# State-space mixing, biased attention and two mixture-of-experts passes in one layer

A Trainium2 kernel in raw Bass, and a series of changes to it. Each change is traced through the code, then its result is given.

The kernel keeps the activations `x` in on-chip memory and applies four residual stages, each behind a layer norm: a state-space block, a mixture of experts, attention with relative bias, and a second mixture of experts. Each of the five engines runs its own instruction stream, and semaphores alone order them. The attention stage loops over batches `b`, and inside each over `STEPS` = 64 steps (16 heads of `QT` = 4 query tiles); the tensor engine computes scores, transposes and `pv` products, the vector engine adds bias and normalises, and the scalar engine runs exponentials and evacuates PSUM banks. `values` fills `bank[6]` with 512 columns of `v` at a time, the scalar engine copies the lower half under `a_va`, and the vector engine copies the upper half under `a_vd`. Matrix products that need precision are built by `three` from high and low float32r parts.

## The inputs

The reference program's inputs, by name, type and shape:

~~~text
L0_attn_a_x: float32 [4, 512, 128]
L0_attn_a_log_Lam_real: float32 [64]
L0_attn_a_Lam_imag: float32 [64]
L0_attn_a_B_real: float32 [64, 128]
L0_attn_a_B_imag: float32 [64, 128]
L0_attn_a_C_real: float32 [128, 64]
L0_attn_a_C_imag: float32 [128, 64]
L0_attn_a_D: float32 [128]
L0_attn_a_log_dt: float32 [1]
L0_attn_a_W_out: float32 [128, 128]
L0_attn_a_b_out: float32 [128]
L0_attn_b_Wq: float32 [128, 1024]
L0_attn_b_Wk: float32 [128, 1024]
L0_attn_b_Wv: float32 [128, 1024]
L0_attn_b_Wo: float32 [1024, 128]
L0_attn_b_rel_bias_table: float32 [32, 16]
L0_ffn_router_w: float32 [8, 128]
L0_ffn_w_gate: float32 [8, 128, 256]
L0_ffn_w_up: float32 [8, 128, 256]
L0_ffn_w_down: float32 [8, 256, 128]
~~~

## The kernel

This version passes the check below. Parts that the changes do not touch are left out, as marked.

~~~python
import math
from contextlib import ExitStack
import concourse.bass as bass
from concourse import mybir
import numpy as np
F32 = mybir.dt.float32
F32R = mybir.dt.float32r
U32 = mybir.dt.uint32
ACT = mybir.ActivationFunctionType
ALU = mybir.AluOpType
P = 128
BANK = 512
MAGIC = 1.5 * 2.0**23
GRID = 1.5 * 2.0**10
TWO_PI_1 = 6.28125
TWO_PI_2 = float(np.float32(round((2 * math.pi - TWO_PI_1) * 2**20) / 2**20))
TWO_PI_3 = float(2 * math.pi - TWO_PI_1 - TWO_PI_2)
PI_BELOW = 3.1415925
LN_EPS = 1e-5
GATE_EPS = 1e-10
NEG_START = 3.0e38
def build(nc, t, out):
    B, S, D = t["x"].shape
    N = t["lam_re"].shape[0]
    E, _, FH = t["w_gate"].shape
    NB, H = t["table"].shape
    DK = t["Wq"].shape[1] // H
    TILES = B * S // P
    QT = S // P
    CH = TILES // QT
    PAIRS = H // 2
    STEPS = H * QT
    MT = FH // P
    EW = 2 * FH + MT * D
    BAND = S + (QT - 1) * P
    assert D == P and 2 * N == P and 2 * DK == P and S == BANK and MT == 2 and CH == B
    with ExitStack() as ctx:
        def sem(name):
            return ctx.enter_context(nc.semaphore(name))
        def sb_in(stack, name, shape, dt=F32):
            return stack.enter_context(nc.sbuf_tensor(name, shape, dt))
        def sb(name, shape, dt=F32):
            return sb_in(ctx, name, shape, dt)
        bank = [ctx.enter_context(nc.psum_tensor(f"bank{i}", [P, BANK], F32)) for i in range(8)]
# ... lines 45 to 65 left out
        with ExitStack() as st:
# ... lines 67 to 72 left out
            wqT = sb_in(st, "wqT", [P, PAIRS, P])
            wkT = sb_in(st, "wkT", [P, PAIRS, P])
            af = sb_in(st, "qk_f32", [P, H, P])
            rw = sb_in(st, "rw_sb", [E, D])
# ... lines 77 to 106 left out
        with ExitStack() as st:
# ... lines 108 to 118 left out
            gcol = sb_in(st, "gate_col", [P, 2, TILES])
            silu = sb_in(st, "silu", [P, MT, BANK])
            hid = sb_in(st, "hid", [P, MT, BANK])
            hid_hi = sb_in(st, "hid_hi", [P, 2, MT, BANK], F32R)
            hid_lo = sb_in(st, "hid_lo", [P, 2, MT, BANK], F32R)
        with ExitStack() as st:
            th = sb_in(st, "t_hi", [P, 2, S], F32R)
            tl = sb_in(st, "t_lo", [P, 2, S], F32R)
            probT = sb_in(st, "probT", [P, 2, 2, QT, S])
            oT = sb_in(st, "oT", [P, PAIRS, S])
            v = sb_in(st, "v", [P, QT, H * DK])
            xbh = sb_in(st, "xb_hi", [P, S], F32R)
# ... lines 131 to 135 left out
            flat = xn[:, :, :].rearrange("p n d -> p (n d)")
            negs = [flat[:, i * BANK:(i + 1) * BANK] for i in range(2)]
            prob = [flat[:, (2 + i) * BANK:(3 + i) * BANK] for i in range(2)] + [prob_own[:, i, :] for i in range(2)]
        bias_dram = nc.dram_tensor("bias_rows", (H, 2 * BANK), F32, kind="Internal").ap()
        x_in = [sem(f"x_in{c}") for c in range(CH)]
        ld_small = sem("ld_small")
        ld_attn = sem("ld_attn")
# ... lines 143 to 158 left out
        def ln_sems(k):
            return {n: sem(f"ln{k}_{n}") for n in ("dve", "sd", "xn", "t", "hi", "lo")}
        LN = [ln_sems(k) for k in range(4)]
        def moe_sems(k):
            names = ("lg", "rt", "ex", "ld0", "ld1", "sp", "w", "g", "u", "sg", "mul", "hi", "hl", "d", "acc", "gc")
            return {n: sem(f"moe{k}_{n}") for n in names}
        MOE = [moe_sems(k) for k in range(2)]
# ... lines 166 to 174 left out
        a_ev = sem("a_ev")
        a_pv = sem("a_pv")
        a_o = sem("a_o")
        a_xb = sem("a_xb")
        a_vp = sem("a_vp")
        a_va = sem("a_va")
        a_vd = sem("a_vd")
        a_wo = sem("a_wo")
        a_x = sem("a_x")
        s_out = sem("s_out")
        def three(pe, dst, lh, ll, rh, rl, start=True, stop=True):
            nc.tensor.matmul(dst, lh, rh, start=start, stop=False)
            nc.tensor.matmul(dst, lh, rl, start=False, stop=False)
            return nc.tensor.matmul(dst, ll, rh, start=False, stop=stop)
        def ln_vector(dve, k, ready):
            q, n_done = LN[k], [0]
            def link(ins):
                n_done[0] += 1
                ins.then_inc(q["dve"], 1)
                dve.wait_ge(q["dve"], n_done[0])
            for n in range(TILES):
                if n % QT == 0:
                    ready(n // QT)
                last = nc.vector.bn_stats(stats[:, n, :], x[:, n, :])
            link(last)
            for n in range(TILES):
                last = nc.vector.bn_aggr(mv[:, n, :], stats[:, n, :])
            link(last)
            link(nc.vector.tensor_scalar(var[:, :], mv[:, :, 1], LN_EPS, None, ALU.add))
            dve.wait_ge(q["sd"], 1)
            link(nc.vector.reciprocal(rstd[:, :], sd[:, :]))
            link(nc.vector.tensor_tensor(newt[:, :], rstd[:, :], rstd[:, :], ALU.mult))
            link(nc.vector.tensor_tensor(newt[:, :], newt[:, :], var[:, :], ALU.mult))
            link(nc.vector.tensor_scalar(newt[:, :], newt[:, :], -0.5, 1.5, ALU.mult, ALU.add))
            link(nc.vector.tensor_tensor(rstd[:, :], rstd[:, :], newt[:, :], ALU.mult))
            for c in range(CH):
                for n in range(c * QT, (c + 1) * QT):
                    last = nc.vector.tensor_scalar(xn[:, n, :], x[:, n, :], mv[:, n, 0:1], rstd[:, n:n + 1],
                                                   ALU.subtract, ALU.mult)
                last.then_inc(q["xn"], 1)
            for c in range(CH):
                dve.wait_ge(q["hi"], c + 1)
                sl = slice(c * BANK, (c + 1) * BANK)
                nc.vector.tensor_tensor(xl[:, sl], bank[6 + c % 2][:, :], xh[:, sl].bitcast(F32),
                                        ALU.subtract).then_inc(q["lo"], 1)
        def ln_scalar(act, k):
            q = LN[k]
            act.wait_ge(q["dve"], 3)
            nc.scalar.activation(sd[:, :], var[:, :], ACT.Sqrt).then_inc(q["sd"], 1)
            for c in range(CH):
                act.wait_ge(q["t"], c + 1)
                nc.scalar.copy(xh[:, c * BANK:(c + 1) * BANK], bank[6 + c % 2][:, :]).then_inc(q["hi"], 1)
        def ln_tensor(pe, k):
            q = LN[k]
            for c in range(CH):
                pe.wait_ge(q["xn"], c + 1)
                if c >= 2:
                    pe.wait_ge(q["lo"], c - 1)
                for j in range(QT):
                    last = nc.tensor.transpose(bank[6 + c % 2][:, j * P:(j + 1) * P], xn[:, c * QT + j, :], ident[:, :])
                last.then_inc(q["t"], 1)
        def moe_tensor(pe, k):
            q = MOE[k]
            pe.wait_ge(LN[2 * k + 1]["lo"], CH)
            for n in range(TILES):
                tok = slice(n * P, (n + 1) * P)
                last = three(pe, bank[4][:, n * E:(n + 1) * E], xh[:, tok], xl[:, tok], rwh[:, :], rwl[:, :])
            last.then_inc(q["lg"], 1)
            def gate_up(i, j, first):
                s, par, c = 8 * i + j, j // CH, j % CH
                tok = slice(c * BANK, (c + 1) * BANK)
                if c == 0:
                    pe.wait_ge(q["w"], 2 * i + par + 1)
                for m in range(MT):
                    if not (first and j == 0):
                        pe.wait_ge(q["mul"], 2 * s - 1 + m)
                    for w, name in ((0, "g"), (1, "u")):
                        col = slice(w * FH + m * P, w * FH + (m + 1) * P)
                        three(pe, bank[2 * m + w][:, :], w_hi[:, par, col], w_lo[:, par, col], xh[:, tok],
                              xl[:, tok]).then_inc(q[name], 1)
            def down(i, j, first):
                s, jj = 8 * i + j - 1, (j - 1) % 8
                par, buf = jj // CH, jj % 2
                pe.wait_ge(q["hl"], 2 * s + 2)
                if not (first and j <= 2):
                    pe.wait_ge(q["acc"], s - 1)
                elif j == 1:
                    pe.wait_ge(q["rt"], 1)
                for n in range(QT):
# ... lines 264 to 270 left out
            def body(i, first):
                for j in range(8):
                    gate_up(i, j, first)
                    if not (first and j == 0):
                        down(i, j, first)
            body(0, True)
# ... lines 277 to 279 left out
        def moe_scalar(act, k):
            q = MOE[k]
            act.wait_ge(q["rt"], 2)
            nc.scalar.activation(gw[:, :, :], top[:, :, 0:2], ACT.Exp, scale=-1.0).then_inc(q["ex"], 1)
            def body(i, first):
                for j in range(8):
                    s, buf = 8 * i + j, j % 2
                    for m in range(MT):
                        act.wait_ge(q["g"], 2 * s + m + 1)
                        if not (first and j == 0):
                            act.wait_ge(q["mul"], 2 * s - 1 + m)
                        nc.scalar.activation(silu[:, m, :], bank[2 * m][:, :], ACT.Silu).then_inc(q["sg"], 1)
                    for m in range(MT):
                        act.wait_ge(q["mul"], 2 * s + m + 1)
                        if not (first and j < 2):
                            act.wait_ge(q["d"], s - 1)
                        nc.scalar.copy(hid_hi[:, buf, m, :], hid[:, m, :]).then_inc(q["hi"], 1)
# ... lines 297 to 299 left out
        def moe_vector(dve, k):
            q = MOE[k]
            n_done = [0]
            def link(ins):
                n_done[0] += 1
                ins.then_inc(q["rt"], 1)
                dve.wait_ge(q["rt"], n_done[0])
# ... lines 307 to 332 left out
            def hidden(i, j, first):
                s, buf = 8 * i + j, j % 2
                if j % CH == 0:
                    if not first:
                        dve.wait_ge(q["acc"], 4 * (2 * i + j // CH) - 4)
                    nc.vector.tensor_copy(gcol[:, j // CH, :], gates[:, :, 2 * i + j // CH]).then_inc(q["gc"], 1)
                for m in range(MT):
                    dve.wait_ge(q["sg"], 2 * s + m + 1)
                    dve.wait_ge(q["u"], 2 * s + m + 1)
                    if not (first and j == 0):
                        dve.wait_ge(q["hl"], 2 * s - 1 + m)
                    nc.vector.tensor_tensor(hid[:, m, :], silu[:, m, :], bank[2 * m + 1][:, :],
                                            ALU.mult).then_inc(q["mul"], 1)
                for m in range(MT):
                    dve.wait_ge(q["hi"], 2 * s + m + 1)
                    if not (first and j < 2):
                        dve.wait_ge(q["d"], s - 1)
                    nc.vector.tensor_tensor(hid_lo[:, buf, m, :], hid[:, m, :], hid_hi[:, buf, m, :].bitcast(F32),
                                            ALU.subtract).then_inc(q["hl"], 1)
            def accumulate(i, j, first):
                s, jj = 8 * i + j - 1, (j - 1) % 8
                dve.wait_ge(q["d"], s + 1)
                dve.wait_ge(q["gc"], 2 * i + (1 if j > CH else 0) + (1 if j > 0 else 0))
                if not (first and j <= CH):
                    dve.wait_ge(q["acc"], s - 3)
                for n in range(QT):
                    tile = (jj % CH) * QT + n
                    last = nc.vector.scalar_tensor_tensor(
                        out=x[:, tile, :], in0=bank[4 + jj % 2][:, n * P:(n + 1) * P],
                        scalar=gcol[:, jj // CH, tile:tile + 1], in1=x[:, tile, :], op0=ALU.mult, op1=ALU.add)
                last.then_inc(q["acc"], 1)
            def body(i, first):
                for j in range(8):
                    hidden(i, j, first)
                    if not (first and j == 0):
                        accumulate(i, j, first)
            body(0, True)
# ... lines 370 to 372 left out
        def moe_sync(sp, k):
            q = MOE[k]
            def load(e, par, i, first):
                if not first:
                    sp.wait_ge(q["w"], 2 * i + par - 1)
                ld = q["ld0"] if par == 0 else q["ld1"]
                sp.dma_start(w_raw[:, par, 0:FH], t["w_gate"][e]).then_inc(ld, 16)
                sp.dma_start(w_raw[:, par, FH:2 * FH], t["w_up"][e]).then_inc(ld, 16)
                sp.dma_start(w_raw[:, par, 2 * FH:EW].rearrange("p (m d) -> p m d", m=MT),
                             t["w_down"][e].rearrange("(m p) d -> p m d", p=P)).then_inc(ld, 16)
            for par in range(2):
                load(par, par, 0, True)
            with sp.Fori(1, E // 2) as i:
                for par in range(2):
                    load(2 * i + par, par, i, False)
        def moe_pool(pool, k):
            q = MOE[k]
            def split(i, par, first):
                pool.wait_ge(q["ld0"] if par == 0 else q["ld1"], 48 * i + 48)
                if not first:
                    pool.wait_ge(q["d"], 8 * i + 4 * par - 4)
                nc.gpsimd.tensor_tensor(w_hi[:, par, :], w_raw[:, par, :], ones[:, :].to_broadcast([P, EW]),
                                        ALU.mult).then_inc(q["sp"], 1)
                pool.wait_ge(q["sp"], 2 * i + par + 1)
                nc.gpsimd.tensor_tensor(w_lo[:, par, :], w_raw[:, par, :], w_hi[:, par, :].bitcast(F32),
                                        ALU.subtract).then_inc(q["w"], 1)
            for par in range(2):
                split(0, par, True)
            with pool.Fori(1, E // 2) as i:
                for par in range(2):
                    split(i, par, False)
        def first_batch(b):
            return isinstance(b, int) and b == 0
        LAG = 3
        PV_LAG = 8 + LAG
        def at_tensor(pe):
            pe.wait_ge(LN[2]["lo"], CH)
            def head_t(b, h):
                tok = bass.ds(b * S, S)
                if not (first_batch(b) and h == 0):
                    pe.wait_ge(a_lo, b * H + h)
                three(pe, bank[4][:, :], ah[:, h, :], al[:, h, :], xh[:, tok], xl[:, tok]).then_inc(a_q, 1)
            def scores(b, s):
                h, qt, buf = s // QT, s % QT, s % 2
                tok = bass.ds(b * S, S)
                if qt == 0:
                    pe.wait_ge(a_lo, b * H + h + 1)
                if not (first_batch(b) and s < 2):
                    pe.wait_ge(a_m, b * STEPS + s - 1)
                q = slice(qt * P, (qt + 1) * P)
                three(pe, bank[buf][:, :], th[:, h % 2, q], tl[:, h % 2, q], xh[:, tok], xl[:, tok]).then_inc(a_s, 1)
            def transposes(b, s):
                pe.wait_ge(a_n, b * STEPS + s + 1)
                if not (first_batch(b) and s < 2):
                    pe.wait_ge(a_ev, b * STEPS + s - 1)
                for j in range(QT):
                    last = nc.tensor.transpose(bank[2 + s % 2][:, j * P:(j + 1) * P],
                                               prob[s % 4][:, j * P:(j + 1) * P], ident[:, :])
                last.then_inc(a_t, 1)
            def pv(b, g, i):
                half, kt = i // QT, i % QT
                if i == 0:
                    pe.wait_ge(a_ev, b * STEPS + 8 * g + 8)
                    if not (first_batch(b) and g < 2):
                        pe.wait_ge(a_o, b * PAIRS + g - 1)
                if g == 0 and half == 0:
                    pe.wait_ge(a_va, b * QT + kt + 1)
                    pe.wait_ge(a_vd, b * QT + kt + 1)
                if g == 1 and i == 0 and not first_batch(b):
                    pe.wait_ge(a_x, b)
                q = slice(half * 2 * P, (half + 1) * 2 * P)
                for r in range(2):
                    h = 2 * g + r
                    last = nc.tensor.matmul(bank[5 + 2 * (g % 2)][r * DK:(r + 1) * DK, q],
                                            v[:, kt, h * DK:(h + 1) * DK], probT[:, g % 2, r, kt, q],
                                            start=(kt == 0), stop=(kt == QT - 1))
                last.then_inc(a_pv, 1)
            def values(b, kt, r):
                if kt == 0 and r == 0:
                    pe.wait_ge(a_xb, 32 * b + 32)
                if r == 1:
                    pe.wait_ge(a_va, b * QT + kt + 1)
                elif not (first_batch(b) and kt == 0):
                    pe.wait_ge(a_vd, b * QT + kt)
                tok, col = slice(kt * P, (kt + 1) * P), slice(r * BANK, (r + 1) * BANK)
                three(pe, bank[6][:, :], xbh[:, tok], xbl[:, tok], wvh[:, col], wvl[:, col]).then_inc(a_vp, 1)
            def project(b, qt):
                if qt == 0:
                    pe.wait_ge(a_o, b * PAIRS + PAIRS)
                for g in range(PAIRS):
                    last = nc.tensor.matmul(bank[7][:, qt * P:(qt + 1) * P], oT[:, g, qt * P:(qt + 1) * P],
                                            wo[:, g, :], start=(g == 0), stop=(g == PAIRS - 1))
                if qt == QT - 1:
                    last.then_inc(a_wo, 1)
            def body(b, first):
                head_t(b, 0)
                for s in range(STEPS):
                    if 7 <= s <= 10:
                        values(b, s - 7, 0)
                    scores(b, s)
                    if s % QT == 1 and s + QT < STEPS:
                        head_t(b, s // QT + 1)
                    if s >= LAG:
                        transposes(b, s - LAG)
                    elif not first:
                        transposes(b - 1, STEPS + s - LAG)
                    g, i = (s - PV_LAG) // 8, (s - PV_LAG) % 8
                    if g >= 0:
                        pv(b, g, i)
                    elif not first:
                        pv(b - 1, PAIRS + g, i)
                    if 7 <= s <= 10:
                        values(b, s - 7, 1)
                    if 12 <= s <= 15 and not first:
                        project(b - 1, s - 12)
            body(0, True)
            with pe.Fori(1, B) as b:
                body(b, False)
            for s in range(STEPS - LAG, STEPS):
                transposes(B - 1, s)
            for s in range(STEPS, STEPS + PV_LAG):
                pv(B - 1, (s - PV_LAG) // 8, (s - PV_LAG) % 8)
            for qt in range(QT):
                project(B - 1, qt)
        def at_vector(dve):
            def low(b, h):
                dve.wait_ge(a_hi, b * H + h + 1)
                nc.vector.tensor_tensor(tl[:, h % 2, :], bank[4][:, :], th[:, h % 2, :].bitcast(F32),
                                        ALU.subtract).then_inc(a_lo, 1)
            def reciprocals(b, s):
                buf = s % 4
                nc.vector.reciprocal(inv[:, buf:buf + 1], total[:, buf:buf + 1]).then_inc(a_r, 1)
            def biased(b, s):
                h, qt, buf = s // QT, s % QT, s % 2
                top_col = BAND - 1 - (QT - 1 - qt) * P
                row_bias = bass.AP(band, h * BAND + top_col, [[H * BAND, P], [-1, S]])
                nc.vector.tensor_tensor_reduce(out=negs[buf], in0=bank[buf][:, :], in1=row_bias,
                                               scale=-1.0, scalar=NEG_START, op0=ALU.add, op1=ALU.min,
                                               accum_out=peak[:, buf:buf + 1]).then_inc(a_m, 1)
            def normalise(b, s):
                buf = s % 4
                dve.wait_ge(a_r, b * STEPS + s + 1)
                nc.vector.tensor_scalar(prob[buf], prob[buf], inv[:, buf:buf + 1], None, ALU.mult).then_inc(a_n, 1)
            def value(b, kt):
                dve.wait_ge(a_vp, b * 2 * QT + 2 * kt + 2)
                if not first_batch(b):
                    dve.wait_ge(a_pv, b * STEPS - 3 + kt)
                nc.vector.tensor_copy(v[:, kt, BANK:2 * BANK], bank[6][:, :]).then_inc(a_vd, 1)
            def residual(b):
                dve.wait_ge(a_wo, b + 1)
                xb = x[:, bass.ds(b * QT, QT), :].rearrange("p n d -> p (n d)")
                nc.vector.tensor_tensor(xb, bank[7][:, :], xb, ALU.add).then_inc(a_x, 1)
            def body(b, first):
                low(b, 0)
                for s in range(STEPS):
                    dve.wait_ge(a_s, b * STEPS + s + 1)
                    if s >= 2 or not first:
                        dve.wait_ge(a_e, b * STEPS + s - 1)
                    behind = (b, s - 2) if s >= 2 else None if first else (b - 1, STEPS + s - 2)
                    if behind:
                        reciprocals(*behind)
                    biased(b, s)
                    if behind:
                        normalise(*behind)
                    if s % QT == 1 and s + QT < STEPS:
                        low(b, s // QT + 1)
                    if 7 <= s <= 10:
                        value(b, s - 7)
                    if s == 16 and not first:
                        residual(b - 1)
            body(0, True)
            with dve.Fori(1, B) as b:
                body(b, False)
            for s in (STEPS - 2, STEPS - 1):
                dve.wait_ge(a_e, (B - 1) * STEPS + s + 1)
                reciprocals(B - 1, s)
                normalise(B - 1, s)
            residual(B - 1)
        def at_scalar(act):
            def high(b, h):
                act.wait_ge(a_q, b * H + h + 1)
                if not (first_batch(b) and h < 2):
                    act.wait_ge(a_s, b * STEPS + QT * (h - 1))
                nc.scalar.copy(th[:, h % 2, :], bank[4][:, :]).then_inc(a_hi, 1)
            def exponentials(b, s):
                buf = s % 2
                act.wait_ge(a_m, b * STEPS + s + 1)
                if not (first_batch(b) and s < 4):
                    act.wait_ge(a_t, b * STEPS + s - 3)
                nc.scalar.activation(prob[s % 4], negs[buf], ACT.Exp, bias=peak[:, buf:buf + 1], scale=-1.0,
                                     accum_out=total[:, s % 4:s % 4 + 1]).then_inc(a_e, 1)
            def evacuate(b, s):
                g, r, qt = s // 8, (s // QT) % 2, s % QT
                act.wait_ge(a_t, b * STEPS + s + 1)
                if s % 8 in (0, 2) and not (first_batch(b) and g < 2):
                    act.wait_ge(a_pv, b * STEPS + 8 * (g - 2) + (8 if s % 8 else 4))
                nc.scalar.copy(probT[:, g % 2, r, :, qt * P:(qt + 1) * P],
                               bank[2 + s % 2][:, :].rearrange("p (k q) -> p k q", k=QT)).then_inc(a_ev, 1)
            def pair_out(b, g):
                act.wait_ge(a_pv, b * STEPS + 8 * g + 8)
                if g == 0 and not first_batch(b):
                    act.wait_ge(a_wo, b)
                nc.scalar.copy(oT[:, g, :], bank[5 + 2 * (g % 2)][:, :]).then_inc(a_o, 1)
            def value(b, kt):
                act.wait_ge(a_vp, b * 2 * QT + 2 * kt + 1)
                if not first_batch(b):
                    act.wait_ge(a_pv, b * STEPS - 3 + kt)
                nc.scalar.copy(v[:, kt, 0:BANK], bank[6][:, :]).then_inc(a_va, 1)
            def body(b, first):
                high(b, 0)
                for s in range(STEPS):
                    g, k = s // 8, s % 8
                    if s >= LAG:
                        evacuate(b, s - LAG)
                    elif not first:
                        evacuate(b - 1, STEPS + s - LAG)
                    exponentials(b, s)
                    if s % QT == 1 and s + QT < STEPS:
                        high(b, s // QT + 1)
                    if k == LAG:
                        if g > 1:
                            pair_out(b, g - 2)
                        elif not first:
                            pair_out(b - 1, PAIRS + g - 2)
                    if 7 <= s <= 10:
                        value(b, s - 7)
            body(0, True)
            with act.Fori(1, B) as b:
                body(b, False)
            for s in range(STEPS - LAG, STEPS):
                evacuate(B - 1, s)
            for g in (PAIRS - 2, PAIRS - 1):
                pair_out(B - 1, g)
        def at_sync(sp):
            def stage(b, first):
                if not first:
                    sp.wait_ge(a_vp, 2 * QT * b)
                sp.dma_start(xbh[:, :].bitcast(F32), xh[:, bass.ds(b * S, S)].bitcast(F32)).then_inc(a_xb, 16)
                sp.dma_start(xbl[:, :].bitcast(F32), xl[:, bass.ds(b * S, S)].bitcast(F32)).then_inc(a_xb, 16)
            sp.wait_ge(LN[2]["lo"], CH)
            stage(0, True)
            with sp.Fori(1, B) as b:
                stage(b, False)
        def first_buffers_free(eng):
            eng.wait_ge(m_x, CH)
            eng.wait_ge(s_pool, 11)
            eng.wait_ge(bias_out, 16)
        block = ctx.enter_context(nc.Block())
        N_SMALL = 16
        @block.sync
        def _(sp):
            xt = t["x"].rearrange("b (n p) d -> p (b n) d", p=P)
            ot = out.rearrange("b (n p) d -> p (b n) d", p=P)
            for c in range(CH):
                sp.dma_start(x[:, c * QT:(c + 1) * QT, :], xt[:, c * QT:(c + 1) * QT, :]).then_inc(x_in[c], 16)
            small = [
# ... lines 629 to 638 left out
            for dst, src in small:
                sp.dma_start(dst, src).then_inc(ld_small, 16)
            for half in range(2):
                rows = slice(half * N, (half + 1) * N)
                sp.dma_start(lam[rows, 0:1], t["lam_re"].unsqueeze(1)).then_inc(ld_small, 16)
                sp.dma_start(lam[rows, 1:2], t["lam_im"].unsqueeze(1)).then_inc(ld_small, 16)
            for dst, src in ((wq[:, :], t["Wq"]), (wk[:, :], t["Wk"]), (wv[:, :], t["Wv"]),
                             (oh[:, :], t["onehot"]), (table[:, :], t["table"]),
                             (wo[:, :, :], t["Wo"].rearrange("(g p) d -> p g d", p=P))):
                sp.dma_start(dst, src).then_inc(ld_attn, 16)
            sp.wait_ge(s_ev, 6)
            sp.dma_start(bias_dram, bias_row[:, :]).then_inc(bias_out, 16)
            sp.wait_ge(bias_out, 16)
            for h in range(H):
                shifted = bass.AP(bias_dram.tensor, h * 2 * BANK, [[1, P], [1, BAND]])
                sp.dma_start(band[:, h, :], shifted).then_inc(ld_band, 16)
            first_buffers_free(sp)
            moe_sync(sp, 0)
            sp.wait_ge(MOE[0]["acc"], E * CH)
            at_sync(sp)
            sp.wait_ge(a_x, B)
            moe_sync(sp, 1)
            for c in range(CH):
                sp.wait_ge(MOE[1]["acc"], (E - 1) * CH + c + 1)
                sp.dma_start(ot[:, c * QT:(c + 1) * QT, :], x[:, c * QT:(c + 1) * QT, :]).then_inc(s_out, 16)
            sp.wait_ge(s_out, 16 * CH)
        LD_SMALL = 16 * 18
        LD_ATTN = 16 * 6
        @block.tensor
        def _(pe):
            pe.wait_ge(ld_small, LD_SMALL)
            nc.tensor.transpose(bank[0][:, 0:P], b_ri[:, :], ident[:, :])
            nc.tensor.transpose(bank[0][:, P:2 * P], b_ir[:, :], ident[:, :])
            nc.tensor.transpose(bank[0][:, 2 * P:3 * P], w_out[:, :], ident[:, :])
            nc.tensor.transpose(bank[0][:, 3 * P:3 * P + E], rw[:, :], ident[0:E, 0:E]).then_inc(s_tp, 1)
            ln_tensor(pe, 0)
# ... lines 675 to 679 left out
            def ssm_in(b):
                tok = slice(b * S, (b + 1) * S)
                pe.wait_ge(LN[0]["lo"], b + 1)
                if b >= 2:
                    pe.wait_ge(m_z, 4 * (b - 1))
                for r in range(2):
                    last = three(pe, bank[2 + 2 * (b % 2) + r][:, :], bTh[:, r, :], bTl[:, r, :], xh[:, tok], xl[:, tok])
                last.then_inc(m_u, 1)
            def ssm_out(b):
                pe.wait_ge(m_zc, b + 1)
                pe.wait_ge(m_zs, b + 1)
                if b >= 2:
                    pe.wait_ge(m_x, b - 1)
                for n in range(QT):
                    dst, tok = bank[6 + b % 2][:, n * P:(n + 1) * P], slice(n * P, (n + 1) * P)
                    xtok = slice((b * QT + n) * P, (b * QT + n + 1) * P)
                    three(pe, dst, xh[:, xtok], xl[:, xtok], wdh[:, :], wdl[:, :], stop=False)
                    nc.tensor.matmul(dst, zc[:, b % 2, tok], mcs[:, 0, :], start=False, stop=False)
                    last = nc.tensor.matmul(dst, zs[:, b % 2, tok], mcs[:, 1, :], start=False, stop=True)
                last.then_inc(m_o, 1)
            ssm_in(0)
            ssm_in(1)
            pe.wait_ge(ld_attn, LD_ATTN)
            for i, (w, half) in enumerate(((wq, 0), (wq, 1), (wk, 0), (wk, 1))):
                dst = bank[i % 2]
                if i < 2:
                    pe.wait_ge(s_dve, 7)
                else:
                    pe.wait_ge(s_ev, i - 1)
                for j in range(4):
                    col = (4 * half + j) * P
                    last = nc.tensor.transpose(dst[:, j * P:(j + 1) * P], w[:, col:col + P], ident[:, :])
                last.then_inc(s_tp, 1)
            for r in range(2):
                pe.wait_ge(s_ev, 3 + r)
                nc.tensor.matmul(bank[r][0:H, :], table[:, :], oh[:, r * BANK:(r + 1) * BANK], start=True,
                                 stop=True).then_inc(s_tp, 1)
            for g in range(4):
# ... lines 718 to 734 left out
        def _(act):
# ... lines 736 to 749 left out
            for r in range(2):
                act.wait_ge(s_tp, 7 + r)
                nc.scalar.copy(bias_row[:, r * BANK:(r + 1) * BANK], bank[r][0:H, :]).then_inc(s_ev, 1)
            for g in range(4):
                act.wait_ge(s_tp, 9 + g)
# ... lines 755 to 763 left out
        def _(pool):
            n_done = [1]
            nc.gpsimd.memset(ones[:, :], 1.0).then_inc(s_pool, 1)
            def split(hi, lo, src):
                nc.gpsimd.tensor_copy(hi, src).then_inc(s_pool, 1)
                n_done[0] += 1
                pool.wait_ge(s_pool, n_done[0])
                nc.gpsimd.tensor_tensor(lo, src, hi.bitcast(F32), ALU.subtract).then_inc(s_pool, 1)
                n_done[0] += 1
# ... lines 773 to 775 left out
            split(rwh[:, :], rwl[:, :], rwT[:, :])
            for c in range(CH):
                pool.wait_ge(LN[0]["xn"], c + 1)
                xc = x[:, c * QT:(c + 1) * QT, :]
# ... lines 780 to 796 left out
        def _(dve):
            n_done = [0]
            def link(ins):
                n_done[0] += 1
                ins.then_inc(s_dve, 1)
                dve.wait_ge(s_dve, n_done[0])
            DT, THETA, M, TURNS, REST, FINE, TMP = 0, 2, 4, 5, 6, 7, 8
            col = lambda i: cols[:, i:i + 1]
            nc.vector.memset(cols[:, 15:16], math.pi / 2)
            dve.wait_ge(s_act, 2)
# ... lines 807 to 819 left out
            link(nc.vector.tensor_scalar(wcT[:, 1, N:P], c_ri[:, 0, :], -1.0, None, ALU.mult))
            ln_vector(dve, 0, lambda c: dve.wait_ge(x_in[c], 16))
            dve.wait_ge(s_tp, 2)
            link(nc.vector.tensor_copy(mcs[:, :, :].rearrange("p r d -> p (r d)"), bank[1][:, 0:2 * D]))
# ... lines 824 to 846 left out
            for b in range(B):
# ... lines 848 to 863 left out
                if b > 0:
                    ssm_residual = b - 1
                    dve.wait_ge(m_o, b)
                    dve.wait_ge(s_bias, CH)
                    xb = x[:, ssm_residual * QT:b * QT, :].rearrange("p n d -> p (n d)")
                    nc.vector.tensor_tensor(xb, bank[6 + ssm_residual % 2][:, :], xb, ALU.add).then_inc(m_x, 1)
            dve.wait_ge(m_o, B)
            xb = x[:, (B - 1) * QT:B * QT, :].rearrange("p n d -> p (n d)")
            nc.vector.tensor_tensor(xb, bank[6 + (B - 1) % 2][:, :], xb, ALU.add).then_inc(m_x, 1)
            ln_vector(dve, 1, lambda c: dve.wait_ge(m_x, c + 1))
            first_buffers_free(dve)
            moe_vector(dve, 0)
            ln_vector(dve, 2, lambda c: dve.wait_ge(MOE[0]["acc"], (E - 1) * CH + c + 1))
            dve.wait_ge(ld_band, 16 * H)
            at_vector(dve)
            ln_vector(dve, 3, lambda c: dve.wait_ge(a_x, c + 1))
            moe_vector(dve, 1)
_NAMES = {
    "x": "L0_attn_a_x", "lam_re": "L0_attn_a_log_Lam_real", "lam_im": "L0_attn_a_Lam_imag",
    "B_real": "L0_attn_a_B_real", "B_imag": "L0_attn_a_B_imag", "C_real": "L0_attn_a_C_real",
    "C_imag": "L0_attn_a_C_imag", "D": "L0_attn_a_D", "log_dt": "L0_attn_a_log_dt",
    "W_out": "L0_attn_a_W_out", "b_out": "L0_attn_a_b_out", "Wq": "L0_attn_b_Wq", "Wk": "L0_attn_b_Wk",
    "Wv": "L0_attn_b_Wv", "Wo": "L0_attn_b_Wo", "table": "L0_attn_b_rel_bias_table",
    "router_w": "L0_ffn_router_w", "w_gate": "L0_ffn_w_gate", "w_up": "L0_ffn_w_up", "w_down": "L0_ffn_w_down",
}
def bucket_onehot(seq, buckets, max_distance=128):
    d = seq - 1 - np.arange(2 * seq - 1)
    half, exact = buckets // 2, buckets // 4
    far = np.log(np.maximum(np.abs(d), 1).astype(np.float32) / np.float32(exact))
    far = far / np.float32(math.log(max_distance / exact)) * np.float32(half - exact)
    far = np.minimum(exact + far.astype(np.int32), half - 1)
    bucket = (d > 0) * half + np.where(np.abs(d) < exact, np.abs(d), far)
    hot = np.zeros((buckets, 2 * seq), np.float32)
    hot[bucket, np.arange(2 * seq - 1)] = 1.0
    return hot
def kernel(**inputs):
# ... lines 900 to 909 left out
    for short, a in arrays.items():
        feeds[f"in_{short}"] = a
        aps[short] = nc.dram_tensor(f"in_{short}", a.shape, mybir.dt.from_np(a.dtype), kind="ExternalInput").ap()
    out = nc.dram_tensor("out_0", arrays["x"].shape, F32, kind="ExternalOutput").ap()
# ... lines 914 to 917 left out
~~~

## The check

Each version is built for the chip and then run in the instruction-level simulator with its race detector on. The run must end, and the outputs must be finite and agree with the reference within bounds. A version can fail by a data race (a PSUM bank conflict among them), a semaphore race, a deadlock, NaN or inf, wrong values, a read of memory that it has not written, or a refusal by the build. The simulator fills memory that was never written with NaN and refuses most reads of bytes that still belong to an earlier tile.

## Change 1, to the kernel above

This one passes the check and is taken as given; a later change starts from it.

~~~diff
--- before.py
+++ after.py
@@ -435,9 +435,10 @@
                     pe.wait_ge(a_ev, b * STEPS + 8 * g + 8)
                     if not (first_batch(b) and g < 2):
                         pe.wait_ge(a_o, b * PAIRS + g - 1)
-                if g == 0 and half == 0:
-                    pe.wait_ge(a_va, b * QT + kt + 1)
-                    pe.wait_ge(a_vd, b * QT + kt + 1)
+                if g == 0 and i == 0:
+                    pe.wait_ge(a_va, b * QT + QT)
+                if g == PAIRS // 2 and i == 0:
+                    pe.wait_ge(a_vd, b * QT + QT)
                 if g == 1 and i == 0 and not first_batch(b):
                     pe.wait_ge(a_x, b)
                 q = slice(half * 2 * P, (half + 1) * 2 * P)
~~~

## Change 2, on top of change 1

This one passes the check and is taken as given; some later changes start from it.

~~~diff
--- before.py
+++ after.py
@@ -405,6 +405,7 @@
             return isinstance(b, int) and b == 0
         LAG = 3
         PV_LAG = 8 + LAG
+        V_STEPS = [[0, 2, 4, 6], [20, 22, 24, 26]]
         def at_tensor(pe):
             pe.wait_ge(LN[2]["lo"], CH)
             def head_t(b, h):
@@ -451,10 +452,12 @@
             def values(b, kt, r):
                 if kt == 0 and r == 0:
                     pe.wait_ge(a_xb, 32 * b + 32)
-                if r == 1:
-                    pe.wait_ge(a_va, b * QT + kt + 1)
-                elif not (first_batch(b) and kt == 0):
-                    pe.wait_ge(a_vd, b * QT + kt)
+                if kt > 0:
+                    pe.wait_ge(a_va if r == 0 else a_vd, b * QT + kt)
+                elif r == 1:
+                    pe.wait_ge(a_va, b * QT + QT)
+                elif not first_batch(b):
+                    pe.wait_ge(a_vd, b * QT)
                 tok, col = slice(kt * P, (kt + 1) * P), slice(r * BANK, (r + 1) * BANK)
                 three(pe, bank[6][:, :], xbh[:, tok], xbl[:, tok], wvh[:, col], wvl[:, col]).then_inc(a_vp, 1)
             def project(b, qt):
@@ -468,22 +471,22 @@
             def body(b, first):
                 head_t(b, 0)
                 for s in range(STEPS):
-                    if 7 <= s <= 10:
-                        values(b, s - 7, 0)
+                    if s in V_STEPS[0]:
+                        values(b, V_STEPS[0].index(s), 0)
                     scores(b, s)
-                    if s % QT == 1 and s + QT < STEPS:
-                        head_t(b, s // QT + 1)
                     if s >= LAG:
                         transposes(b, s - LAG)
                     elif not first:
                         transposes(b - 1, STEPS + s - LAG)
+                    if s % QT == 0 and s + QT < STEPS:
+                        head_t(b, s // QT + 1)
                     g, i = (s - PV_LAG) // 8, (s - PV_LAG) % 8
                     if g >= 0:
                         pv(b, g, i)
                     elif not first:
                         pv(b - 1, PAIRS + g, i)
-                    if 7 <= s <= 10:
-                        values(b, s - 7, 1)
+                    if s in V_STEPS[1]:
+                        values(b, V_STEPS[1].index(s), 1)
                     if 12 <= s <= 15 and not first:
                         project(b - 1, s - 12)
             body(0, True)
@@ -515,9 +518,9 @@
                 dve.wait_ge(a_r, b * STEPS + s + 1)
                 nc.vector.tensor_scalar(prob[buf], prob[buf], inv[:, buf:buf + 1], None, ALU.mult).then_inc(a_n, 1)
             def value(b, kt):
-                dve.wait_ge(a_vp, b * 2 * QT + 2 * kt + 2)
-                if not first_batch(b):
-                    dve.wait_ge(a_pv, b * STEPS - 3 + kt)
+                dve.wait_ge(a_vp, b * 2 * QT + QT + kt + 1)
+                if kt == 0 and not first_batch(b):
+                    dve.wait_ge(a_pv, b * STEPS)
                 nc.vector.tensor_copy(v[:, kt, BANK:2 * BANK], bank[6][:, :]).then_inc(a_vd, 1)
             def residual(b):
                 dve.wait_ge(a_wo, b + 1)
@@ -537,8 +540,8 @@
                         normalise(*behind)
                     if s % QT == 1 and s + QT < STEPS:
                         low(b, s // QT + 1)
-                    if 7 <= s <= 10:
-                        value(b, s - 7)
+                    if s in V_STEPS[1]:
+                        value(b, V_STEPS[1].index(s))
                     if s == 16 and not first:
                         residual(b - 1)
             body(0, True)
@@ -575,9 +578,9 @@
                     act.wait_ge(a_wo, b)
                 nc.scalar.copy(oT[:, g, :], bank[5 + 2 * (g % 2)][:, :]).then_inc(a_o, 1)
             def value(b, kt):
-                act.wait_ge(a_vp, b * 2 * QT + 2 * kt + 1)
-                if not first_batch(b):
-                    act.wait_ge(a_pv, b * STEPS - 3 + kt)
+                act.wait_ge(a_vp, b * 2 * QT + kt + 1)
+                if kt == 0 and not first_batch(b):
+                    act.wait_ge(a_pv, b * STEPS - STEPS // 2)
                 nc.scalar.copy(v[:, kt, 0:BANK], bank[6][:, :]).then_inc(a_va, 1)
             def body(b, first):
                 high(b, 0)
@@ -587,16 +590,16 @@
                         evacuate(b, s - LAG)
                     elif not first:
                         evacuate(b - 1, STEPS + s - LAG)
-                    exponentials(b, s)
                     if s % QT == 1 and s + QT < STEPS:
                         high(b, s // QT + 1)
+                    exponentials(b, s)
                     if k == LAG:
                         if g > 1:
                             pair_out(b, g - 2)
                         elif not first:
                             pair_out(b - 1, PAIRS + g - 2)
-                    if 7 <= s <= 10:
-                        value(b, s - 7)
+                    if s in V_STEPS[0]:
+                        value(b, V_STEPS[0].index(s))
             body(0, True)
             with act.Fori(1, B) as b:
                 body(b, False)
~~~

## Change 3, to the kernel above

~~~diff
--- before.py
+++ after.py
@@ -476,6 +476,8 @@
                         transposes(b, s - LAG)
                     elif not first:
                         transposes(b - 1, STEPS + s - LAG)
+                    if 7 <= s <= 10:
+                        values(b, s - 7, 1)
                     g, i = (s - PV_LAG) // 8, (s - PV_LAG) % 8
                     if g >= 0:
                         pv(b, g, i)
~~~

The change inserts a call `values(b, s - 7, 1)` between `transposes` and `pv` for steps 7 to 10, and leaves the existing call after `pv` in place. Two things are to be checked: whether the `a_vp` thresholds in both `value` functions and in `stage` match the increments that `values` makes, and whether `bank[6]` is never written while a `value` copy may still read it.

Each `values` call adds one to `a_vp`. Steps 7 to 10 now make three calls each, 12 per batch, while `2 * kt + 1`, `2 * kt + 2` and `2 * QT * b` assume 8. The scalar `value(0, 1)` wants 3, which the third call for `kt` 0 supplies. `stage` for batch 1 wants 8, met in step 9 with four calls still to come. The thresholds no longer match.

In step 7 of batch 0, `values(0, 0, 0)` brings `a_vp` to 1. The inserted call waits for `a_va` at 1, writes `bank[6]` and brings `a_vp` to 2. That releases the vector `value(0, 0)`, which reads `bank[6]`. The remaining call then waits for `a_va` at 1, already true, and writes `bank[6]` again without any wait on `a_vd`. The Trainium skill's "PSUM — Partial Sum Buffer" calls this a bank collision.

In later batches the inserted call also waits for a scalar `value` that needs `a_pv` at `64 * b - 3`, from the `pv` behind it. Batch 0 skips that `a_pv` wait, so the collision comes first.

Verdict: it fails with a data race.

Result: the version failed with a data race.

~~~text
PsumBankConflict: PSUM bank conflict (core 0): DVE READ(bank6) and the earlier PE WRITE(bank6) both use PSUM bank 6, partitions 0-31, and nothing orders them: the earlier instruction is PE instruction #1452 and engine DVE is only synchronized with PE instructions through #1451. Two engines may not access one 2048-byte PSUM bank within the same 32-partition quadrant at the same time, reads included and whether or not their bytes overlap (here partitions 0-127 on PE and 0-127 on DVE): the bank is one single-ported RAM per partition and the hardware does not arbitrate. On trn2 the NEFF runs to completion and NRT reports TRAINIUM_NC_ERROR_TYPE_PSUM_COLLISION (NRT_EXEC_COMPLETED_WITH_ERR, code 1004), a colliding read can return corrupted data and a colliding Activation or DVE write is mostly dropped; measured for every pairing of a PE write, an Activation read or write and a DVE read or write in one block, clean across quadrants and across banks. Order the two with a semaphore wait, or put them on different banks. (neuron-cc's scheduler fences such pairs, in a pass concourse does not run; Tile serializes the accesses to each PSUM bank.)
[cut]
~~~

## Change 4, on top of change 2

~~~diff
--- before.py
+++ after.py
@@ -663,7 +663,7 @@
             sp.wait_ge(a_x, B)
             moe_sync(sp, 1)
             for c in range(CH):
-                sp.wait_ge(MOE[1]["acc"], (E - 1) * CH + c + 1)
+                sp.wait_ge(MOE[1]["acc"], c + 1)
                 sp.dma_start(ot[:, c * QT:(c + 1) * QT, :], x[:, c * QT:(c + 1) * QT, :]).then_inc(s_out, 16)
             sp.wait_ge(s_out, 16 * CH)
         LD_SMALL = 16 * 18
@@ -877,7 +877,7 @@
             ln_vector(dve, 1, lambda c: dve.wait_ge(m_x, c + 1))
             first_buffers_free(dve)
             moe_vector(dve, 0)
-            ln_vector(dve, 2, lambda c: dve.wait_ge(MOE[0]["acc"], (E - 1) * CH + c + 1))
+            ln_vector(dve, 2, lambda c: dve.wait_ge(MOE[0]["acc"], c + 1))
             dve.wait_ge(ld_band, 16 * H)
             at_vector(dve)
             ln_vector(dve, 3, lambda c: dve.wait_ge(a_x, c + 1))
~~~

The change lowers the `acc` thresholds before the output DMAs and before the third `ln_vector` from `(E - 1) * CH + c + 1` to `c + 1`. Two things are to be checked: whether each output DMA reads its chunk of `x` only after the last expert's accumulation into it, and whether `bn_stats` in `ln_vector(dve, 2, ...)` reads `x` only after the first MoE's last writes to it have landed.

`accumulate` raises `acc` once per chunk and expert, `E * CH` times in all. The last addition to chunk `c` has number `(E - 1) * CH + c + 1`; number `c + 1` belongs to the first expert. An output DMA released by `c + 1` is not held behind the last expert's additions. That fault lies in the second MoE, after attention.

`ln_vector(dve, 2, ...)` comes earlier, and its waits reach only `acc` at 4. Stronger cover is left by the last `accumulate`, `s = E * CH - 1`: it waits for `d` at `s + 1`, and `down` for that `s` waits for `acc` at `s - 1`, or `E * CH - 2`. This covers chunks 0 and 1. Chunk 2's last write is number `E * CH - 1`, so `bn_stats` on `x[:, 8, :]` reads it unordered.

The Trainium skill's "VectorE: DVE Perf Modes" wants a semaphore for a same-engine read after write. It also says that one intervening instruction removes the stale read; several intervene here, so the stale read measured there is not shown for this case, but without the semaphore the simulator still counts the read as a race.

Verdict: it fails with a data race.

Result: the version failed with a data race.

~~~text
RaceCondition: Single-core race (core 0)
READ(x_res) without proper synchronization with prior op WRITE(x_res) which is DVE instruction #477, but this READ is only synchronized with DVE instructions through #476.
Prior Instruction I-6631 : DVE TensorScalarPtr wait:S[moe0_acc]>=R[DVE_tmp_6470] out=[dt.float32@x_res_set+1024:[[2048, 128], [1, 128]]] in=[dt.float32@bank4_set:[[512, 128], [1, 128]], dt.float32@gate_col_set+24:[[32, 128], [1, 1]], dt.float32@x_res_set+1024:[[2048, 128], [1, 128]]] op0=AluOpType.mult reverse0=False op1=AluOpType.add reverse1=False apply_transpose=False is_tensor_scalar_addr=False is_scalar_tensor_tensor=True is_tensor_tensor_scan=False negate_second_output=False 
[cut]
~~~

## Change 5, on top of change 2

~~~diff
--- before.py
+++ after.py
@@ -538,7 +538,7 @@
                     biased(b, s)
                     if behind:
                         normalise(*behind)
-                    if s % QT == 1 and s + QT < STEPS:
+                    if s % QT == 2 and s + QT < STEPS:
                         low(b, s // QT + 1)
                     if s in V_STEPS[1]:
                         value(b, V_STEPS[1].index(s))
@@ -658,7 +658,7 @@
                 sp.dma_start(band[:, h, :], shifted).then_inc(ld_band, 16)
             first_buffers_free(sp)
             moe_sync(sp, 0)
-            sp.wait_ge(MOE[0]["acc"], E * CH)
+            sp.wait_ge(MOE[0]["acc"], CH)
             at_sync(sp)
             sp.wait_ge(a_x, B)
             moe_sync(sp, 1)
~~~

The change moves the vector engine's in-loop `low` call from `s % QT == 1` to `s % QT == 2`, and lowers the sync engine's `acc` wait before `at_sync` from `E * CH` to `CH`. Two things are to be checked: whether the DMAs into `xbh` and `xbl` start only after the first MoE has finished, and whether `a_lo` still advances in time for `scores` and `head_t`.

`at_sync` opens with `sp.wait_ge(LN[2]["lo"], CH)`, ahead of `stage(0, True)`. The vector engine raises that semaphore in `ln_vector(dve, 2, ...)`, whose `bn_stats` loop first waits for `MOE[0]["acc"]` at `(E - 1) * CH + c + 1`, which is `E * CH` for the last chunk. Every `accumulate` waits for `q["d"]` of its own step, so the expert matmuls lie behind that count too. The DMAs into `xbh` and `xbl` therefore follow the whole first MoE, whether the earlier wait names `CH` or `E * CH`.

With `s % QT == 2`, `low(b, h)` runs in vector step `4 * h - 2`, for `h` 1 to 15, the same 15 calls per batch. It needs `high(b, h)` from scalar step `4 * h - 3`, and the vector step itself needs `scores` through `4 * h - 2` and `exponentials` through `4 * h - 4`. The first users of its `a_lo` count, `16 * b + h + 1`, are `scores(b, 4 * h)` and, for `h` below 15, `head_t(b, h + 1)`, both in tensor step `4 * h`. In steps 22 and 26 `low` stands before `value`, so that step's `value` cannot hold it back, and the `value` calls of earlier steps need fills from earlier tensor steps. `a_lo` arrives without any forward dependence.

Verdict: it passes the check.

Result: the version passed the check.
